# A change to a kernel

A Trainium2 kernel in raw Bass. Each change is traced through the code before it is run; then its result is given, and at the end why.

## The inputs

From the reference program:

~~~python
kernel_name = 'mk_seq_preln_d1_jaxref_r8_549cf1'
_drawn_inputs = setup_inputs
def setup_inputs(seed: int=0):
    np.random.seed(seed)
    _w = jnp.asarray
    def _L0_attn_setup():
        import jax, jax.numpy as jnp
        import numpy as np
        EPS = 1e-05
        HEADS = 16
        DIM_HEAD = 64
        SCALE = DIM_HEAD ** (-0.5)
        def _layernorm(x, g, b):
            mu = jnp.mean(x, axis=-1, keepdims=True)
            var = jnp.var(x, axis=-1, keepdims=True)
            return (x - mu) * jax.lax.rsqrt(var + EPS) * g + b
        key = jax.random.key(seed)
        ks = jax.random.split(key, 4)
        b, n, dim = (2, 256, 128)
        inner = HEADS * DIM_HEAD
        x = jax.random.normal(ks[0], (b, n, dim), dtype=jnp.float32)
        Wq = jax.random.normal(ks[1], (dim, inner), dtype=jnp.float32) * dim ** (-0.5)
        Wkv = jax.random.normal(ks[2], (dim, 2 * DIM_HEAD), dtype=jnp.float32) * dim ** (-0.5)
        Wo = jax.random.normal(ks[3], (inner, dim), dtype=jnp.float32) * inner ** (-0.5)
        return {'x': x, 'ln1_g': jnp.ones((dim,), jnp.float32), 'ln1_b': jnp.zeros((dim,), jnp.float32), 'Wq': Wq, 'Wkv': Wkv, 'Wo': Wo, 'ln2_g': jnp.ones((dim,), jnp.float32), 'ln2_b': jnp.zeros((dim,), jnp.float32)}
    _L0_attn_in = _L0_attn_setup()
    def _L0_ffn_setup():
        import jax, jax.numpy as jnp
        import numpy as np
        H = 128
        F = 512
        E = 8
        TOP_K = 2
        B, S = (1, 256)
        key = jax.random.key(seed)
        k0, k1, k2, k3 = jax.random.split(key, 4)
        hidden_states = jax.random.normal(k0, (B, S, H), dtype=jnp.float32)
        gate_w = jax.random.normal(k1, (E, H), dtype=jnp.float32) * 0.02
        gate_up_w = jax.random.normal(k2, (E, 2 * F, H), dtype=jnp.float32) * 0.02
        down_w = jax.random.normal(k3, (E, H, F), dtype=jnp.float32) * 0.02
        return {'hidden_states': hidden_states, 'gate_w': gate_w, 'gate_up_w': gate_up_w, 'down_w': down_w}
    _L0_ffn_in = _L0_ffn_setup()
    _d = {'L0_attn_x': _L0_attn_in['x'], 'L0_attn_ln1_g': _L0_attn_in['ln1_g'], 'L0_attn_ln1_b': _L0_attn_in['ln1_b'], 'L0_attn_Wq': _L0_attn_in['Wq'], 'L0_attn_Wkv': _L0_attn_in['Wkv'], 'L0_attn_Wo': _L0_attn_in['Wo'], 'L0_attn_ln2_g': _L0_attn_in['ln2_g'], 'L0_attn_ln2_b': _L0_attn_in['ln2_b'], 'L0_ffn_gate_w': _L0_ffn_in['gate_w'], 'L0_ffn_gate_up_w': _L0_ffn_in['gate_up_w'], 'L0_ffn_down_w': _L0_ffn_in['down_w']}
    _x0 = _d['L0_attn_x']
    _d['L0_attn_x'] = jax.random.normal(jax.random.fold_in(jax.random.key(seed), 1), (4, 512, 128), dtype=_x0.dtype)
    del _x0
    return _d
def setup_inputs(seed=0):
    import zlib
    import numpy as np
    out = dict(_drawn_inputs(seed))
    spreads = {'L0_attn_ln1_g': (1.0, 0.2),
     'L0_attn_ln1_b': (0.0, 0.1),
     'L0_attn_ln2_g': (1.0, 0.2),
     'L0_attn_ln2_b': (0.0, 0.1)}
    factors = {'L0_ffn_gate_w': 8.0, 'L0_ffn_gate_up_w': 8.0, 'L0_ffn_down_w': 8.0}
    for name, (base, spread) in spreads.items():
        noise = np.random.default_rng([zlib.crc32(name.encode()), seed]).standard_normal(out[name].shape)
        drawn = base * np.exp(spread * noise) if base else spread * noise
        out[name] = jnp.asarray(drawn.astype(out[name].dtype))
    for name, factor in factors.items():
        out[name] = (out[name] * factor).astype(out[name].dtype)
    return out
~~~

## The kernel

This version passes the check below. Parts that the changes do not touch are left out, as marked.

~~~python
from contextlib import ExitStack
import concourse.bass as bass
from concourse import mybir
F32 = mybir.dt.float32
F32R = mybir.dt.float32r
U32 = mybir.dt.uint32
ALU = mybir.AluOpType
ACT = mybir.ActivationFunctionType
AX_X = mybir.AxisListType.X
P = 128
HEADS = 16
DH = 64
EPS = 1e-5
UH = 8
UP = UH // 2
JT = 4
TOP_K = 2
Q_SLOTS = 12
SUM_SLOTS = 6
RAW_SLOTS = 5
def attention_schedule(units):
    slots, lead = UH * JT, MAX_LEAD
    placed = []
    def place(slot, order, kind, u, a):
        placed.append((slot, order, (kind, u, a)))
    for n, kind in enumerate(IN_STEPS):
        place(FIRST_V_AT if kind in ("V", "VC") else -1000 + n, 4, kind, 0, 0)
        for b in range(1, units // 2):
            place(2 * slots * (b - 1) + IN_AT[n] + (LATER if b == 1 else 0), 4, kind, b, 0)
    for b in range(units // 2 - 1):
        at, lag = (AFTER_AT, 2) if b < units // 2 - 2 else (LATE_AFTER_AT, 1)
        for n, kind in enumerate(AFTER_STEPS):
            place(2 * slots * (b + 1) + at[n], 4, kind, b, 0)
        for n in range(TOP_K * JT):
            place(2 * slots * (b + 1) + at[-2] + lag * n, 4.5, "SEND", b, n)
    for pair in range(units * UP):
        u, p = divmod(pair, UP)
        at = (-30, -13, *FIRST_Q_AT)[pair] if pair < 4 else 8 * pair - 19 - lead
        place(at, 3, "Q", u, p)
        place(at + 1, 3, "QHI", u, p)
        place(at + 1, 4, "QLO", u, p)
# ... lines 42 to 51 left out
        after = slots * (u + 1)
# ... lines 53 to 68 left out
                    place(start + 6 + c, 8, "NORM", u, pair)
                    place(max(start + 8 + c, after + HALF_AT[1]), 9, "OUT", u, pair)
    return [step for _, _, step in sorted(placed, key=lambda entry: entry[:2])]
MAX_LEAD = 6
IN_STEPS = ("STAT0", "APPLY0", "XT", "XL", "K", "KL", "V", "VC")
IN_AT = (5, 14, 18, 18, 21, 22, 25, 26)
AFTER_AT = (29, 30, 33, 43, 51, 52, 54, 54, 55, 57, 58, 60, 66, 68, 70)
LATE_AFTER_AT = (29, 30, 33, 41, 45, 47, 48, 48, 49, 50, 52, 54, 57, 59, 61)
PV_AT = (6, 8, 9, 11)
NORM_AT = (14, 17, 19, 22)
OUT_LAG = 5
RECIP_AT = (6, 7, 8, 10, 12)
SUM_AT = (-7, 5)
HALF_AT = (-9, 0)
FIRST_Q_AT = (-3, 3)
FIRST_SHIFT_AT = (-6, 2)
FIRST_V_AT = 5
LATER = 8
VECTOR_HEADS = (3, 5, 7)
def shifts(units):
    return [(0, 2), (2, 2)] + [(head, 4) for head in range(4, units * UH, 4)]
EXPERTS = 8
SLOT = P
ROW = P + 2
NOWHERE = 1 << 20
FIRST_TILES = 17
EARLY_WEIGHTS = 4
AFTER_STEPS = ("YT", "YSTAT", "YADD", "XSTAT", "XNORM", "X3T", "LOGIT", "CHOOSE0", "CHOOSE1", "CHOOSE2",
               "CHOOSE3", "CHOOSE4", "RANK", "PLACE", "LIST")
def kernel_body(nc, x, ln1_g, ln1_b, wq, wkv, wo, ln2_g, ln2_b, gate_wT, gate_upT, downT,
                              eye, head_rows, sum_rows, low_parts, lower, out):
    NB, S, D = x.shape
    T = NB * S
    TPB = S // P
    E = gate_wT.shape[1]
    F = gate_upT.shape[2] // 2
    FC = F // P
    UNITS = NB * HEADS // UH
    PAIRS = HEADS // 2
    SCALE = float(DH) ** -0.5
# ... lines 109 to 111 left out
    sorted_rows = nc.dram_tensor("sorted_rows", [(E + 1) * T, ROW], F32).ap()
    parts = nc.dram_tensor("parts", [TOP_K * T, P], F32).ap()
    NT = (TOP_K * T + E * (SLOT - 1)) // SLOT
    REST = NT - FIRST_TILES
    JS = T // SLOT
    assert FIRST_TILES * SLOT < TOP_K * (NB - 1) * S - E * (SLOT - 1) + SLOT
    LB = NB - 1
    FILLS = (E + 1) * T // S
# ... lines 120 to 123 left out
    with ExitStack() as whole:
        def sb(stack, name, shape, dt=F32):
            return stack.enter_context(nc.sbuf_tensor(name, shape, dt))
        def ps(stack, name, shape):
            return stack.enter_context(nc.psum_tensor(name, shape, F32))
        def sem(name):
            return whole.enter_context(nc.semaphore(name))
# ... lines 131 to 143 left out
        xr = sb(whole, "xr", [P, TOP_K, TPB, ROW])
        ids = sb(whole, "ids", [P, NB, TOP_K, TPB], U32)
        before = sb(whole, "before", [P, P])
# ... lines 147 to 149 left out
        places = sb(whole, "places", [P, REST])
# ... lines 151 to 153 left out
        tri = sb(whole, "tri", [P, E, E])
# ... lines 155 to 157 left out
        cmp = sb(whole, "cmp", [P, TPB, E, E])
# ... lines 159 to 168 left out
        more = sb(whole, "more", [P, E])
        more_upto = sb(whole, "more_upto", [P, E])
        begun = sb(whole, "begun", [P, E + 1])
        turned_from = sb(whole, "turned_from", [P, E])
        passed = sb(whole, "passed", [P, REST, E])
        tile_e = sb(whole, "tile_e", [P, REST])
        tile_j = sb(whole, "tile_j", [P, REST])
        tile_at = sb(whole, "tile_at", [P, 2, NT], U32)
        steps_more = sb(whole, "steps_more", [P, E, JS])
# ... lines 178 to 185 left out
        dve_own = sem("dve_own")
# ... lines 187 to 206 left out
        rows_sent = sem("rows_sent")
        tiles_ready = sem("tiles_ready")
        w_in = [sem(f"w_in{e}") for e in range(E)]
        down_mm = sem("down_mm")
        count = {"dve": 0, "pool": 0, "ln": 0, "ln_pool": 0, "ln_dve": 0}
        def link(dve, ins):
            ins.then_inc(dve_own, 1)
            count["dve"] += 1
            dve.wait_ge(dve_own, count["dve"])
        def link_pool(pool, ins):
            ins.then_inc(pool_own, 1)
            count["pool"] += 1
            pool.wait_ge(pool_own, count["pool"])
        norm_of = {"STAT0": xn_ready, "YSTAT": y_normed, "XSTAT": x3_ready}
        applied = [(norm_of[kind], b + 1) for kind, b, _ in
                   [*steps, *((kind, LB, 0) for kind in AFTER_STEPS)] if kind in norm_of]
        def ln_moments(dve, tile):
            if count["ln_dve"]:
                dve.wait_ge(ln_rstd, count["ln_dve"])
            count["ln_dve"] += 1
            for t in range(TPB):
                last = nc.vector.bn_stats(stats[:, t, :], tile[:, t, :])
            link(dve, last)
            for t in range(TPB):
                last = nc.vector.bn_aggr(moments[:, t, :], stats[:, t, :])
            last.then_inc(ln_stats, 1)
        def ln_rsqrt(pool, twice=False):
            scale, add = (1.0 + EPS, EPS * EPS) if twice else (1.0, EPS)
            count["ln_pool"] += 1
            pool.wait_ge(ln_stats, count["ln_pool"])
            if count["ln_pool"] >= 2:
                pool.wait_ge(*applied[count["ln_pool"] - 2])
            nc.gpsimd.tensor_scalar(neg_mean[:, :], moments[:, :, 0], -1.0, 1.0, ALU.mult, ALU.mult)
            link_pool(pool, nc.gpsimd.tensor_scalar(var_eps[:, :], moments[:, :, 1], scale, add, ALU.mult, ALU.add))
            link_pool(pool, nc.gpsimd.tensor_tensor(rstd[:, :], var_eps[:, :], minus_half[:, :], ALU.pow))
            nc.gpsimd.tensor_tensor(offset[:, :], neg_mean[:, :], rstd[:, :], ALU.mult).then_inc(ln_rstd, 1)
        def ln_apply(act, dst, src):
            count["ln"] += 1
            act.wait_ge(ln_rstd, count["ln"])
            for t in range(TPB):
                last = nc.scalar.activation(dst[:, t, :], src[:, t, :], ACT.Identity, bias=offset[:, t:t + 1],
                                            scale=rstd[:, t:t + 1])
            return last
        def after_bank_read(kind, b):
            return {"YT": (z_ready, b + 1), "X3T": (x3T_ready, b + 1), "LOGIT": (logit_less, b + 1),
                    "RANK": (rank_read, b + 1)}[kind]
        def after_tensor(pe, kind, b, bank):
            if kind == "YT":
                pe.wait_ge(y_ready, b + 1)
                for t in range(TPB):
                    last = nc.tensor.transpose(bank[:, t * P:(t + 1) * P], yT[:, t * P:(t + 1) * P], ident[:, :])
                last.then_inc(y_turned, 1)
            if kind == "X3T":
                pe.wait_ge(x3_ready, b + 1)
                for t in range(TPB):
                    last = nc.tensor.transpose(bank[:, t * P:(t + 1) * P], xr[:, 0, t, 0:P], ident[:, :])
                last.then_inc(x3_turned, 1)
            if kind == "LOGIT":
                pe.wait_ge(x3T_ready, b + 1)
                if b == 0:
                    pe.wait_ge(consts2_in, 64)
                for t in range(TPB):
                    last = nc.tensor.matmul(bank[:, t * E:(t + 1) * E], x3T[:, t * P:(t + 1) * P], gw[:, :],
                                            start=True, stop=True)
                last.then_inc(logit_mm, 1)
            if kind == "RANK":
                pe.wait_ge(picked_ready, b + 1)
                if b == 0:
                    pe.wait_ge(consts_set, 1)
                nc.tensor.matmul(bank[:, 0:TPB * E], before[:, :], picked[:, :, :].rearrange("p t e -> p (t e)"),
                                 start=True, stop=False)
                last = nc.tensor.matmul(bank[:, 0:TPB * E], ones[:, :],
                                        upto[:, 0:TPB, :].rearrange("p t e -> p (t e)"), start=False, stop=True)
                if b >= LB - 1:
                    last = nc.tensor.matmul(bank[:, TPB * E:(TPB + 1) * E], ones[:, :], upto[:, TPB, :], start=True,
                                            stop=True)
                last.then_inc(rank_mm, 1)
        def after_scalar(act, kind, b, bank):
            if kind == "YT":
                act.wait_ge(y_turned, b + 1)
                nc.scalar.activation(z[:, :, :], bank[:, :].rearrange("p (t d) -> p t d", d=P),
                                     ACT.Copy).then_inc(z_ready, 1)
            if kind == "YADD":
                ln_apply(act, z, z).then_inc(y_normed, 1)
            if kind == "XNORM":
                if b >= 1:
                    act.wait_ge(x3_turned, b)
                    act.wait_ge(x3_copied, b)
                    act.wait_ge(rows_sent, 16 * TOP_K * TPB * b)
                ln_apply(act, xr[:, 0, :, 0:P], x1[:, b * TPB:(b + 1) * TPB, :]).then_inc(x3_ready, 1)
            if kind == "X3T":
                act.wait_ge(x3_turned, b + 1)
                nc.scalar.activation(x3T[:, :], bank[:, :], ACT.Copy).then_inc(x3T_ready, 1)
                act.wait_ge(x3_ready, b + 1)
                nc.scalar.activation(xr[:, 1, :, 0:P], xr[:, 0, :, 0:P], ACT.Copy).then_inc(x3_copied, 1)
            if kind == "CHOOSE0":
                act.wait_ge(logit_less, b + 1)
                nc.scalar.activation(pr[:, :, :], pr[:, :, :], ACT.Exp).then_inc(prob_exp, 1)
        def after_gpsimd(pool, kind, b):
            if kind in ("YSTAT", "XSTAT"):
                ln_rsqrt(pool)
            if kind == "YADD":
# ... lines 309 to 314 left out
                link_pool(pool, nc.gpsimd.tensor_tensor(z[:, :, :], z[:, :, :],
                                                        b2[:, :].unsqueeze(1).broadcast_to([P, TPB, P]), ALU.add))
                nc.gpsimd.tensor_tensor(tiles, tiles, z[:, :, :], ALU.add).then_inc(y_added, 1)
            if kind == "PLACE":
                if b == 0:
                    pool.wait_ge(rows_filled, 16 * FILLS)
                else:
                    pool.wait_ge(rows_sent, 16 * TOP_K * TPB * b)
                link_pool(pool, nc.gpsimd.tensor_copy(xr[:, :, :, P + 1].bitcast(U32), ids[:, b, :, :]))
                pool.wait_ge(place_ready, b + 1)
                pool.wait_ge(x3_copied, b + 1)
        def send_rows(i):
            n, t = divmod(i, TPB)
            nc.gpsimd.indirect_dma_start(
                out=sorted_rows, out_offset=bass.IndirectOffsetOnAxis(ap=place_i[:, n, t:t + 1], axis=0),
                in_=xr[:, n, t, :], in_offset=None, bounds_check=E * T - 1,
                oob_is_err=False).then_inc(rows_sent, 16)
        def after_vector(dve, kind, b, bank):
            tiles = x1[:, b * TPB:(b + 1) * TPB, :]
# ... lines 334 to 339 left out
            if kind == "CHOOSE0":
# ... lines 341 to 343 left out
                nc.vector.tensor_tensor(pr[:, :, :], logits, most[:, :].unsqueeze(2).broadcast_to([P, TPB, E]),
                                        ALU.subtract).then_inc(logit_less, 1)
            if kind == "CHOOSE1":
                dve.wait_ge(prob_exp, b + 1)
# ... lines 348 to 361 left out
            if kind == "CHOOSE4":
# ... lines 363 to 371 left out
                    link(dve, nc.vector.memset(upto[:, 0, :], 0.0))
                for t in range(TPB):
                    last = nc.vector.tensor_tensor(upto[:, t + 1, :], upto[:, t, :], picked[:, t, :], ALU.add)
                    if t < TPB - 1:
                        link(dve, last)
                last.then_inc(picked_ready, 1)
                link(dve, nc.vector.tensor_tensor(of_pick[:, :, :, :], pick[:, :, :, :],
                                                  pr[:, :, :].unsqueeze(1).broadcast_to([P, TOP_K, TPB, E]), ALU.mult))
                link(dve, nc.vector.tensor_reduce(share[:, :, :], of_pick[:, :, :, :], AX_X, ALU.add))
                link(dve, nc.vector.tensor_tensor(most[:, :], share[:, 0, :], share[:, 1, :], ALU.add))
                link(dve, nc.vector.reciprocal(over[:, :], most[:, :]))
                nc.vector.tensor_tensor(xr[:, :, :, P], share[:, :, :],
                                        over[:, :].unsqueeze(1).broadcast_to([P, TOP_K, TPB]), ALU.mult)
# ... lines 385 to 397 left out
                dve.wait_ge(rank_read, b + 1)
                link(dve, nc.vector.tensor_tensor(of_pick[:, :, :, :], pick[:, :, :, :],
                                                  rank[:, :, :].unsqueeze(1).broadcast_to([P, TOP_K, TPB, E]),
                                                  ALU.mult))
                link(dve, nc.vector.tensor_reduce(place_f[:, :, :], of_pick[:, :, :, :], AX_X, ALU.add))
                nc.vector.tensor_copy(place_i[:, :, :], place_f[:, :, :]).then_inc(place_ready, 1)
            if kind == "LIST" and b >= LB - 1:
                list_tiles(dve, b == LB)
        def list_tiles(dve, rest):
            count = REST if rest else FIRST_TILES
            link(dve, nc.vector.tensor_reduce(more[:, :], steps_more[:, :, :], AX_X, ALU.add))
            if rest:
                link(dve, nc.vector.tensor_tensor(more[:, :], more[:, :], begun[:, 0:E], ALU.subtract))
            other = more[:, :].unsqueeze(1).broadcast_to([P, E, E])
            link(dve, nc.vector.tensor_tensor(cmp[:, 0, :, :], other, tri[:, :, :], ALU.mult))
            link(dve, nc.vector.tensor_reduce(more_upto[:, :], cmp[:, 0, :, :], AX_X, ALU.add))
            if not rest:
                link(dve, nc.vector.tensor_scalar(turned_from[:, :], more_upto[:, :], -1.0, float(FIRST_TILES), ALU.mult,
                                                  ALU.add))
                link(dve, nc.vector.scalar_tensor_tensor(out=begun[:, 0:E], in0=turned_from[:, :], scalar=0.0,
                                                         in1=more[:, :], op0=ALU.max, op1=ALU.min))
            link(dve, nc.vector.tensor_tensor(more_upto[:, :], more_upto[:, :], more[:, :], ALU.add))
            links = [P, count, E]
            link(dve, nc.vector.tensor_tensor(passed[:, 0:count, :], more_upto[:, :].unsqueeze(1).broadcast_to(links),
                                              places[:, 0:count].unsqueeze(2).broadcast_to(links), ALU.is_le))
            link(dve, nc.vector.tensor_reduce(tile_e[:, 0:count], passed[:, 0:count, :], AX_X, ALU.add))
            if rest:
                link(dve, nc.vector.tensor_tensor(turned_from[:, :], begun[:, 1:E + 1], begun[:, 0:E], ALU.subtract))
                link(dve, nc.vector.tensor_tensor(more[:, :], more[:, :], turned_from[:, :], ALU.subtract))
            link(dve, nc.vector.tensor_tensor(passed[:, 0:count, :], passed[:, 0:count, :],
                                              more[:, :].unsqueeze(1).broadcast_to(links), ALU.mult))
            link(dve, nc.vector.tensor_reduce(tile_j[:, 0:count], passed[:, 0:count, :], AX_X, ALU.add))
            link(dve, nc.vector.tensor_tensor(tile_j[:, 0:count], places[:, 0:count], tile_j[:, 0:count], ALU.subtract))
            if rest:
                link(dve, nc.vector.tensor_tensor(tile_j[:, 0:count], tile_j[:, 0:count],
                                                  begun[:, 0:1].broadcast_to([P, count]), ALU.add))
            link(dve, nc.vector.tensor_scalar(tile_j[:, 0:count], tile_j[:, 0:count], float(JS - 1), float(SLOT), ALU.min,
                                              ALU.mult))
            link(dve, nc.vector.scalar_tensor_tensor(out=tile_j[:, 0:count], in0=tile_e[:, 0:count], scalar=float(T),
                                                     in1=tile_j[:, 0:count], op0=ALU.mult, op1=ALU.add))
            link(dve, nc.vector.tensor_scalar(tile_e[:, 0:count], tile_e[:, 0:count], float(E - 1), None, ALU.min))
            at = slice(FIRST_TILES, NT) if rest else slice(0, FIRST_TILES)
            nc.vector.tensor_copy(tile_at[:, 0, at], tile_e[:, 0:count])
            nc.vector.tensor_copy(tile_at[:, 1, at], tile_j[:, 0:count]).then_inc(tiles_ready, 1)
        def raw_down(e):
            return raw_w[e][:, 2 * F:2 * F + FC * P].rearrange("p (c n) -> p c n", n=P)
        def load_expert(sp, e):
            sp.dma_start(raw_w[e][:, 0:2 * F], gate_upT[e]).then_inc(w_in[e], 16)
            sp.dma_start(raw_down(e), downT[e].rearrange("(c p) n -> p c n", p=P)).then_inc(w_in[e], 16)
        with ExitStack() as att:
# ... lines 448 to 501 left out
            def vector_sums(head):
                return head // UH == last_unit and head % UH in VECTOR_HEADS
# ... lines 504 to 506 left out
            def sums_done(eng, heads):
                eng.wait_ge(head_sum, sum(h < heads for h in gpsimd_heads))
                if any(h < heads for h in vector_heads):
                    eng.wait_ge(vec_sum, sum(h < heads for h in vector_heads))
            def recips(u, pair):
                return u + 1 + (u == last_unit and pair >= 2)
            def k_bank(b):
                return pv_ps if b == 0 else q_ps
            block = att.enter_context(nc.Block())
            @block.sync
            def _(sp):
                sp.dma_start(x1[:, 0:TPB, :], x_t[0]).then_inc(x1_in[0], 16)
                for dst, src in ((ident[:, :], eye), (gcol[:, :], ln1_g.rearrange("(p o) -> p o", o=1)),
                                 (bcol[:, :], ln1_b.rearrange("(p o) -> p o", o=1)),
                                 (hs_raw, head_rows), (sumsel[:, :, :], sum_rows), (low_rows[:, :], low_parts)):
                    sp.dma_start(dst, src).then_inc(consts_in, 16)
                sp.dma_start(wk_raw[:, 0:DH], wkv[:, 0:DH]).then_inc(wkv_in, 16)
                sp.dma_start(wk_raw[:, DH:P], wkv[:, 0:DH]).then_inc(wkv_in, 16)
                sp.dma_start(wv_raw, wkv[:, DH:2 * DH]).then_inc(wkv_in, 16)
                sp.dma_start(wq_raw, wq).then_inc(wq_in, 16)
                sp.dma_start(wof[:, :, :], wo.rearrange("(c p) n -> p c n", p=P)).then_inc(wo_in, 16)
                for b in range(1, NB):
                    sp.dma_start(x1[:, b * TPB:(b + 1) * TPB, :], x_t[b]).then_inc(x1_in[b], 16)
                for dst, src in ((g2[:, :], ln2_g.partition_broadcast(P)), (b2[:, :], ln2_b.partition_broadcast(P)),
                                 (gw[:, :], gate_wT), (tri[:, :, :], lower)):
                    sp.dma_start(dst, src).then_inc(consts2_in, 16)
                for kind, u, a in steps:
                    if kind == "SHIFT":
                        head, heads = shift_heads[u]
                        sp.wait_ge(mrow_ready, u + 1)
                        if head >= Q_SLOTS:
                            sp.wait_ge(score_mm, (head + heads - Q_SLOTS) * JT)
                        slot = head % Q_SLOTS
                        sp.dma_start(q_hm[DH:DH + 1, slot:slot + heads, :].bitcast(F32),
                                     mrow[0:heads, u % 2, :].bitcast(F32)).then_inc(mrow_in[u % 2], 16)
                        if u == 0:
                            sp.wait_ge(blank_set, 1)
                        for n in range(4 * u, min(4 * u + 4, FILLS)):
                            sp.dma_start(sorted_rows[n * S:(n + 1) * S, :].rearrange("(p r) c -> p r c", r=TPB),
                                         blank[:, :, :]).then_inc(rows_filled, 16)
                    if kind == "V" and u == NB - 1:
                        for e in range(EARLY_WEIGHTS):
                            load_expert(sp, e)
            @block.gpsimd
            def _(pool):
                nc.gpsimd.memset(minus_half[:, :], -0.5).then_inc(half_set, 1)
                pool.wait_ge(half_set, 1)
                def split(raw_ap, high, low, done):
                    link_pool(pool, nc.gpsimd.tensor_scalar(high, raw_ap, 1.0, 1.0, ALU.mult, ALU.mult))
                    nc.gpsimd.tensor_tensor(low, raw_ap, high.bitcast(F32), ALU.subtract).then_inc(done, 1)
                def set_constants(pool):
                    link_pool(pool, nc.gpsimd.memset(blank[:, :, :], 0.0))
# ... lines 559 to 758 left out
                def product(dst, wh, wl, mh, ml, start, stop):
                    nc.tensor.matmul(dst, wh, mh, start=start, stop=False, skip_group_check=True)
                    nc.tensor.matmul(dst, wl, mh, start=False, stop=False, skip_group_check=True)
                    return nc.tensor.matmul(dst, wh, ml, start=False, stop=stop, skip_group_check=True)
                def bank_read(kind, u, a):
                    if kind in AFTER_STEPS:
                        return after_bank_read(kind, u)
                    return {"XT": (xnT_sb, u + 1), "K": (kl_ready, u + 1), "V": (v_ready, u + 1),
                            "Q": (q_lo, 2 * (u * UP + a + 1)), "SHIFT": (mrow_ready, u + 1)}[kind]
# ... lines 768 to 887 left out
        with ExitStack() as moe:
            GU, DN = 2 * F, FC * 2 * P
# ... lines 890 to 893 left out
            EOW = 4
# ... lines 895 to 905 left out
            SHARED = NT - (GU + FC * P + ROW - 1) // ROW
# ... lines 907 to 915 left out
                hl_ready low_ready eow_ready out_ready out_sent""".split()
            (wh_ready, wl_ready, wd_ready, xt_mm, xeh_ready, xel_ready, gate_mm, up_mm, gelu_done, ha_ready, ht_mm, hh_ready,
             hl_ready, low_ready, eow_ready, out_ready, out_sent) = [sem(n) for n in names]
            xs_in = [sem(f"xs_in{k}") for k in range(NT)]
            parts_sent = [sem(f"parts_sent{n}") for n in range(EOW)]
            parts_in = [sem(f"parts_in{b}") for b in range(NB)]
            BETWEEN = {"LOGIT": 0, "CHOOSE0": 0, "CHOOSE1": 1, "CHOOSE2": 2, "CHOOSE3": 3, "CHOOSE4": 4, "RANK": 6,
                       "PLACE": 7, "LIST": 8}
            BEFORE = [kind for kind in AFTER_STEPS if kind not in BETWEEN]
            SEND_AT = 8
            def between(k):
                return [kind for kind in AFTER_STEPS if BETWEEN.get(kind) == k]
            def sent(eng, k):
                eng.wait_ge(parts_sent[k % EOW], 16 * (k // EOW + 1))
            block2 = moe.enter_context(nc.Block())
            @block2.sync
            def _(sp):
                def load_rows(k):
                    at = sp.value_load(tile_at[0:1, 1, k:k + 1], min_val=0, max_val=(E + 1) * T - SLOT)
                    sp.dma_start(xs[:, k, :], sorted_rows[bass.ds(at, SLOT), :]).then_inc(xs_in[k], 16)
                for e in range(EARLY_WEIGHTS, E):
                    load_expert(sp, e)
                sp.wait_ge(tiles_ready, 1)
                sp.wait_ge(rows_sent, 16 * TOP_K * TPB * LB)
                for k in range(FIRST_TILES):
                    load_rows(k)
                sp.wait_ge(tiles_ready, 2)
                sp.wait_ge(rows_sent, 16 * TOP_K * TPB * NB)
                sp.wait_ge(wl_ready, E)
                sp.wait_ge(wd_ready, E)
                for k in range(FIRST_TILES, NT):
                    load_rows(k)
                for k in range(NT - EOW, NT):
                    sent(sp, k)
                for b in range(NB):
                    for n in range(TOP_K):
                        sp.dma_start(part_in[:, b, n, :, :], parts[n * T + b * S:n * T + (b + 1) * S, :].rearrange(
                            "(p t) d -> p t d", t=TPB)).then_inc(parts_in[b], 16)
                for b in range(NB):
                    sp.wait_ge(out_ready, b + 1)
                    sp.dma_start(out_t[b], x1[:, b * TPB:(b + 1) * TPB, :]).then_inc(out_sent, 16)
                sp.wait_ge(out_sent, 16 * NB)
            @block2.gpsimd
            def _(pool):
                def low_down(e):
                    pool.wait_ge(wh_ready, 2 * e + 2)
                    nc.gpsimd.tensor_tensor(wd_parts[:, e, :, 1, :], raw_down(e), wd_parts[:, e, :, 0, :].bitcast(F32),
                                            ALU.subtract).then_inc(wd_ready, 1)
                def send(k):
                    pool.wait_ge(eow_ready, k + 1)
                    nc.gpsimd.indirect_dma_start(
                        out=parts, out_offset=bass.IndirectOffsetOnAxis(ap=xs[:, k, P + 1:P + 2].bitcast(U32), axis=0),
                        in_=eow[:, k % EOW, :], in_offset=None, bounds_check=TOP_K * T - 1,
                        oob_is_err=False).then_inc(parts_sent[k % EOW], 16)
                for kind in BEFORE:
                    after_gpsimd(pool, kind, LB)
                    if kind == "YSTAT":
                        low_down(0)
                    if kind == "YADD":
                        low_down(1)
                for e in range(2, E):
                    low_down(e)
                for k in range(NT + 3):
                    for kind in between(k):
                        after_gpsimd(pool, kind, LB)
                    if 0 <= k - SEND_AT < TOP_K * TPB // 2:
                        for i in range(2):
                            send_rows(2 * (k - SEND_AT) + i)
                    if k >= 3:
                        send(k - 3)
            @block2.vector
            def _(dve):
                def low_gate_up(e):
                    cols = slice(e * GU, (e + 1) * GU)
                    dve.wait_ge(wh_ready, 2 * e + 1)
                    nc.vector.tensor_tensor(wl[:, cols], raw_w[e][:, 0:GU], wh[:, cols].bitcast(F32),
                                            ALU.subtract).then_inc(wl_ready, 1)
                def x_low(k):
                    dve.wait_ge(xeh_ready, k + 1)
                    if k >= 2:
                        dve.wait_ge(up_mm, k - 1)
                    nc.vector.tensor_tensor(xel[:, k % 2, :], xt_ps[:, :], xeh[:, k % 2, :].bitcast(F32),
                                            ALU.subtract).then_inc(xel_ready, 1)
                def hidden(k):
                    dve.wait_ge(gelu_done, k + 1)
                    dve.wait_ge(up_mm, k + 1)
                    if k >= 2:
                        dve.wait_ge(ht_mm, k - 1)
                    nc.vector.tensor_tensor(ha[:, k % 2, :], up_ps[:, k % 2, :], gl[:, k % 2, :],
                                            ALU.mult).then_inc(ha_ready, 1)
                def low_part(k):
                    dve.wait_ge(hh_ready, k + 1)
                    nc.vector.tensor_tensor(hl[:, k % 2, :], ht_ps[:, :], hh[:, k % 2, :].bitcast(F32),
                                            ALU.subtract).then_inc(hl_ready, 1)
                def weigh(k):
                    dve.wait_ge(low_ready, k + 1)
                    if k >= EOW:
                        sent(dve, k - EOW)
                    nc.vector.scalar_tensor_tensor(out=eow[:, k % EOW, :], in0=down_ps[:, 0, :],
                                                   scalar=xs[:, k, P:P + 1], in1=low[:, k % 2, :], op0=ALU.mult,
                                                   op1=ALU.add).then_inc(eow_ready, 1)
                for kind in BEFORE:
                    after_vector(dve, kind, LB, bank)
                    if kind == "YSTAT":
                        for e in range(4):
                            low_gate_up(e)
                for e in range(4, E):
                    low_gate_up(e)
                x_low(0)
                for k in range(NT + 3):
                    for kind in between(k):
                        after_vector(dve, kind, LB, bank)
                    if 0 <= k - 3:
                        weigh(k - 3)
                    if k + 1 < NT:
                        x_low(k + 1)
                    if k < NT:
                        hidden(k)
                    if 0 <= k - 1 < NT:
                        low_part(k - 1)
                for b in range(NB):
                    tiles = x1[:, b * TPB:(b + 1) * TPB, :]
                    dve.wait_ge(parts_in[b], 32)
                    link(dve, nc.vector.tensor_tensor(tiles, tiles, part_in[:, b, 0, :, :], ALU.add))
                    nc.vector.tensor_tensor(tiles, tiles, part_in[:, b, 1, :, :], ALU.add).then_inc(out_ready, 1)
            @block2.scalar
            def _(act):
                def high_weights(e):
                    gate_up = slice(e * GU, (e + 1) * GU)
                    act.wait_ge(w_in[e], 32)
                    nc.scalar.activation(wh[:, gate_up], raw_w[e][:, 0:GU], ACT.Copy).then_inc(wh_ready, 1)
                    nc.scalar.activation(wd_parts[:, e, :, 0, :], raw_down(e), ACT.Copy).then_inc(wh_ready, 1)
                def x_high(k):
                    act.wait_ge(xt_mm, k + 1)
                    if k >= 2:
                        act.wait_ge(up_mm, k - 1)
                    nc.scalar.activation(xeh[:, k % 2, :], xt_ps[:, :], ACT.Copy).then_inc(xeh_ready, 1)
                def gelu(k):
                    act.wait_ge(gate_mm, k + 1)
                    if k >= 2:
                        act.wait_ge(ha_ready, k - 1)
                    nc.scalar.activation(gl[:, k % 2, :], gate_ps[:, k % 2, :], ACT.Gelu).then_inc(gelu_done, 1)
                def high_part(k):
                    act.wait_ge(ht_mm, k + 1)
                    if k >= 2:
                        act.wait_ge(down_mm, k - 1)
                    nc.scalar.activation(hh[:, k % 2, :], ht_ps[:, :], ACT.Copy).then_inc(hh_ready, 1)
                def weigh_low(k):
                    act.wait_ge(down_mm, k + 1)
                    if k >= 2:
                        act.wait_ge(eow_ready, k - 1)
                    nc.scalar.activation(low[:, k % 2, :], down_ps[:, 1, :], ACT.Copy,
                                         scale=xs[:, k, P:P + 1]).then_inc(low_ready, 1)
                for kind in BEFORE:
                    after_scalar(act, kind, LB, bank)
                    if kind == "YT":
                        for e in range(3):
                            high_weights(e)
                    if kind == "YADD":
                        for e in range(3, 7):
                            high_weights(e)
                high_weights(7)
                x_high(0)
                for k in range(NT + 3):
                    for kind in between(k):
                        after_scalar(act, kind, LB, bank)
                    if 0 <= k - 3:
                        weigh_low(k - 3)
                    if k + 1 < NT:
                        x_high(k + 1)
                    if k < NT:
                        gelu(k)
                    if 0 <= k - 1 < NT:
                        high_part(k - 1)
            @block2.tensor
            def _(pe):
                def turn_in(k):
                    pe.wait_ge(xs_in[k], 16)
                    if k >= 1:
                        pe.wait_ge(xel_ready, k)
                    nc.tensor.transpose(xt_ps[:, :], xs[:, k, 0:P], ident[:, :]).then_inc(xt_mm, 1)
                def weights(k, of_each, first, width):
                    return bass.ds(tile_expert[k] * of_each + first, width)
                def times(dst, k, first):
                    cols = weights(k, GU, first, F)
                    nc.tensor.matmul(dst, xeh[:, k % 2, :], wh[:, cols], start=True, stop=False)
                    nc.tensor.matmul(dst, xeh[:, k % 2, :], wl[:, cols], start=False, stop=False)
                    return nc.tensor.matmul(dst, xel[:, k % 2, :], wh[:, cols], start=False, stop=True)
                def turn_hidden(k):
                    pe.wait_ge(ha_ready, k + 1)
                    if k >= 1:
                        pe.wait_ge(hl_ready, k)
                    for c in range(FC):
                        part = slice(c * P, (c + 1) * P)
                        last = nc.tensor.transpose(ht_ps[:, part], ha[:, k % 2, part], ident[:, :])
                    last.then_inc(ht_mm, 1)
# ... lines 1112 to 1123 left out
                    last.then_inc(down_mm, 1)
                def step(kind):
                    if kind in ("X3T", "LOGIT", "RANK"):
                        pe.wait_ge(*after_bank_read({"X3T": "YT", "LOGIT": "X3T", "RANK": "LOGIT"}[kind], LB))
                    after_tensor(pe, kind, LB, bank)
                for kind in BEFORE:
                    step(kind)
                tile_expert = []
                turn_in(0)
                for k in range(NT + 2):
                    if k + 1 < NT:
                        turn_in(k + 1)
                    if k < NT:
                        if k in (0, FIRST_TILES):
                            pe.wait_ge(tiles_ready, 1 if k == 0 else 2)
                        if k == 0:
                            pe.wait_ge(wl_ready, E)
# ... lines 1141 to 1167 left out
    for rest in (0, 2):
# ... lines 1169 to 1173 left out
def kernel(**inputs):
# ... lines 1175 to 1178 left out
    def plain(name):
        return _np.ascontiguousarray(inputs[name])
    def turned(name, *axes):
        return _np.ascontiguousarray(_np.transpose(_np.asarray(inputs[name]), axes))
# ... lines 1183 to 1191 left out
    for name, a in data.items():
        arrays[f"in_{name}"] = a
        args.append(nc.dram_tensor(f"in_{name}", a.shape, _mybir.dt.from_np(a.dtype), kind="ExternalInput").ap())
    out = nc.dram_tensor("out_0", data["x"].shape, F32, kind="ExternalOutput").ap()
# ... lines 1196 to 1199 left out
~~~

## The check

Each version is built for the chip and then run in the instruction-level simulator with its race detector on. The run must end, and the outputs must be finite and agree with the reference within bounds. A version can fail by a data race, a semaphore race, a deadlock, NaN or inf, wrong values, a read of memory that it has not written, or a refusal by the build. The simulator fills memory that was never written with NaN and refuses most reads of bytes that still belong to an earlier tile.

## Change 1, to the kernel above

~~~diff
--- before.py
+++ after.py
@@ -32,7 +32,7 @@
         for n, kind in enumerate(AFTER_STEPS):
             place(2 * slots * (b + 1) + at[n], 4, kind, b, 0)
         for n in range(TOP_K * JT):
-            place(2 * slots * (b + 1) + at[-2] + lag * n, 4.5, "SEND", b, n)
+            place(2 * slots * (b + 1) + at[AFTER_STEPS.index("PLACE")] + lag * n, 4.5, "SEND", b, n)
     for pair in range(units * UP):
         u, p = divmod(pair, UP)
         at = (-30, -13, *FIRST_Q_AT)[pair] if pair < 4 else 8 * pair - 19 - lead
@@ -72,8 +72,8 @@
 MAX_LEAD = 6
 IN_STEPS = ("STAT0", "APPLY0", "XT", "XL", "K", "KL", "V", "VC")
 IN_AT = (5, 14, 18, 18, 21, 22, 25, 26)
-AFTER_AT = (29, 30, 33, 43, 51, 52, 54, 54, 55, 57, 58, 60, 66, 68, 70)
-LATE_AFTER_AT = (29, 30, 33, 41, 45, 47, 48, 48, 49, 50, 52, 54, 57, 59, 61)
+AFTER_AT = (29, 30, 33, 43, 51, 52, 54, 54, 55, 57, 58, 60, 61, 66, 68, 70, 71, 72)
+LATE_AFTER_AT = (29, 30, 33, 41, 45, 47, 48, 48, 49, 50, 52, 54, 55, 57, 59, 61, 62, 63)
 PV_AT = (6, 8, 9, 11)
 NORM_AT = (14, 17, 19, 22)
 OUT_LAG = 5
@@ -94,7 +94,7 @@
 FIRST_TILES = 17
 EARLY_WEIGHTS = 4
 AFTER_STEPS = ("YT", "YSTAT", "YADD", "XSTAT", "XNORM", "X3T", "LOGIT", "CHOOSE0", "CHOOSE1", "CHOOSE2",
-               "CHOOSE3", "CHOOSE4", "RANK", "PLACE", "LIST")
+               "CHOOSE3", "CHOOSE4", "CHOOSE5", "RANK", "PLACE", "LIST0", "LIST1", "LIST2")
 def kernel_body(nc, x, ln1_g, ln1_b, wq, wkv, wo, ln2_g, ln2_b, gate_wT, gate_upT, downT,
                               eye, head_rows, sum_rows, low_parts, lower, out):
     NB, S, D = x.shape
@@ -375,6 +375,7 @@
                     if t < TPB - 1:
                         link(dve, last)
                 last.then_inc(picked_ready, 1)
+            if kind == "CHOOSE5":
                 link(dve, nc.vector.tensor_tensor(of_pick[:, :, :, :], pick[:, :, :, :],
                                                   pr[:, :, :].unsqueeze(1).broadcast_to([P, TOP_K, TPB, E]), ALU.mult))
                 link(dve, nc.vector.tensor_reduce(share[:, :, :], of_pick[:, :, :, :], AX_X, ALU.add))
@@ -401,44 +402,47 @@
                                                   ALU.mult))
                 link(dve, nc.vector.tensor_reduce(place_f[:, :, :], of_pick[:, :, :, :], AX_X, ALU.add))
                 nc.vector.tensor_copy(place_i[:, :, :], place_f[:, :, :]).then_inc(place_ready, 1)
-            if kind == "LIST" and b >= LB - 1:
-                list_tiles(dve, b == LB)
-        def list_tiles(dve, rest):
+            if kind in ("LIST0", "LIST1", "LIST2") and b >= LB - 1:
+                list_tiles(dve, kind, b == LB)
+        def list_tiles(dve, kind, rest):
             count = REST if rest else FIRST_TILES
-            link(dve, nc.vector.tensor_reduce(more[:, :], steps_more[:, :, :], AX_X, ALU.add))
-            if rest:
-                link(dve, nc.vector.tensor_tensor(more[:, :], more[:, :], begun[:, 0:E], ALU.subtract))
-            other = more[:, :].unsqueeze(1).broadcast_to([P, E, E])
-            link(dve, nc.vector.tensor_tensor(cmp[:, 0, :, :], other, tri[:, :, :], ALU.mult))
-            link(dve, nc.vector.tensor_reduce(more_upto[:, :], cmp[:, 0, :, :], AX_X, ALU.add))
-            if not rest:
-                link(dve, nc.vector.tensor_scalar(turned_from[:, :], more_upto[:, :], -1.0, float(FIRST_TILES), ALU.mult,
-                                                  ALU.add))
-                link(dve, nc.vector.scalar_tensor_tensor(out=begun[:, 0:E], in0=turned_from[:, :], scalar=0.0,
-                                                         in1=more[:, :], op0=ALU.max, op1=ALU.min))
-            link(dve, nc.vector.tensor_tensor(more_upto[:, :], more_upto[:, :], more[:, :], ALU.add))
             links = [P, count, E]
-            link(dve, nc.vector.tensor_tensor(passed[:, 0:count, :], more_upto[:, :].unsqueeze(1).broadcast_to(links),
-                                              places[:, 0:count].unsqueeze(2).broadcast_to(links), ALU.is_le))
-            link(dve, nc.vector.tensor_reduce(tile_e[:, 0:count], passed[:, 0:count, :], AX_X, ALU.add))
-            if rest:
-                link(dve, nc.vector.tensor_tensor(turned_from[:, :], begun[:, 1:E + 1], begun[:, 0:E], ALU.subtract))
-                link(dve, nc.vector.tensor_tensor(more[:, :], more[:, :], turned_from[:, :], ALU.subtract))
-            link(dve, nc.vector.tensor_tensor(passed[:, 0:count, :], passed[:, 0:count, :],
-                                              more[:, :].unsqueeze(1).broadcast_to(links), ALU.mult))
-            link(dve, nc.vector.tensor_reduce(tile_j[:, 0:count], passed[:, 0:count, :], AX_X, ALU.add))
-            link(dve, nc.vector.tensor_tensor(tile_j[:, 0:count], places[:, 0:count], tile_j[:, 0:count], ALU.subtract))
-            if rest:
-                link(dve, nc.vector.tensor_tensor(tile_j[:, 0:count], tile_j[:, 0:count],
-                                                  begun[:, 0:1].broadcast_to([P, count]), ALU.add))
-            link(dve, nc.vector.tensor_scalar(tile_j[:, 0:count], tile_j[:, 0:count], float(JS - 1), float(SLOT), ALU.min,
-                                              ALU.mult))
-            link(dve, nc.vector.scalar_tensor_tensor(out=tile_j[:, 0:count], in0=tile_e[:, 0:count], scalar=float(T),
-                                                     in1=tile_j[:, 0:count], op0=ALU.mult, op1=ALU.add))
-            link(dve, nc.vector.tensor_scalar(tile_e[:, 0:count], tile_e[:, 0:count], float(E - 1), None, ALU.min))
-            at = slice(FIRST_TILES, NT) if rest else slice(0, FIRST_TILES)
-            nc.vector.tensor_copy(tile_at[:, 0, at], tile_e[:, 0:count])
-            nc.vector.tensor_copy(tile_at[:, 1, at], tile_j[:, 0:count]).then_inc(tiles_ready, 1)
+            if kind == "LIST0":
+                link(dve, nc.vector.tensor_reduce(more[:, :], steps_more[:, :, :], AX_X, ALU.add))
+                if rest:
+                    link(dve, nc.vector.tensor_tensor(more[:, :], more[:, :], begun[:, 0:E], ALU.subtract))
+                other = more[:, :].unsqueeze(1).broadcast_to([P, E, E])
+                link(dve, nc.vector.tensor_tensor(cmp[:, 0, :, :], other, tri[:, :, :], ALU.mult))
+                link(dve, nc.vector.tensor_reduce(more_upto[:, :], cmp[:, 0, :, :], AX_X, ALU.add))
+                if not rest:
+                    link(dve, nc.vector.tensor_scalar(turned_from[:, :], more_upto[:, :], -1.0, float(FIRST_TILES), ALU.mult,
+                                                      ALU.add))
+                    link(dve, nc.vector.scalar_tensor_tensor(out=begun[:, 0:E], in0=turned_from[:, :], scalar=0.0,
+                                                             in1=more[:, :], op0=ALU.max, op1=ALU.min))
+                link(dve, nc.vector.tensor_tensor(more_upto[:, :], more_upto[:, :], more[:, :], ALU.add))
+            if kind == "LIST1":
+                link(dve, nc.vector.tensor_tensor(passed[:, 0:count, :], more_upto[:, :].unsqueeze(1).broadcast_to(links),
+                                                  places[:, 0:count].unsqueeze(2).broadcast_to(links), ALU.is_le))
+                link(dve, nc.vector.tensor_reduce(tile_e[:, 0:count], passed[:, 0:count, :], AX_X, ALU.add))
+                if rest:
+                    link(dve, nc.vector.tensor_tensor(turned_from[:, :], begun[:, 1:E + 1], begun[:, 0:E], ALU.subtract))
+                    link(dve, nc.vector.tensor_tensor(more[:, :], more[:, :], turned_from[:, :], ALU.subtract))
+            if kind == "LIST2":
+                link(dve, nc.vector.tensor_tensor(passed[:, 0:count, :], passed[:, 0:count, :],
+                                                  more[:, :].unsqueeze(1).broadcast_to(links), ALU.mult))
+                link(dve, nc.vector.tensor_reduce(tile_j[:, 0:count], passed[:, 0:count, :], AX_X, ALU.add))
+                link(dve, nc.vector.tensor_tensor(tile_j[:, 0:count], places[:, 0:count], tile_j[:, 0:count], ALU.subtract))
+                if rest:
+                    link(dve, nc.vector.tensor_tensor(tile_j[:, 0:count], tile_j[:, 0:count],
+                                                      begun[:, 0:1].broadcast_to([P, count]), ALU.add))
+                link(dve, nc.vector.tensor_scalar(tile_j[:, 0:count], tile_j[:, 0:count], float(JS - 1), float(SLOT), ALU.min,
+                                                  ALU.mult))
+                link(dve, nc.vector.scalar_tensor_tensor(out=tile_j[:, 0:count], in0=tile_e[:, 0:count], scalar=float(T),
+                                                         in1=tile_j[:, 0:count], op0=ALU.mult, op1=ALU.add))
+                link(dve, nc.vector.tensor_scalar(tile_e[:, 0:count], tile_e[:, 0:count], float(E - 1), None, ALU.min))
+                at = slice(FIRST_TILES, NT) if rest else slice(0, FIRST_TILES)
+                nc.vector.tensor_copy(tile_at[:, 0, at], tile_e[:, 0:count])
+                nc.vector.tensor_copy(tile_at[:, 1, at], tile_j[:, 0:count]).then_inc(tiles_ready, 1)
         def raw_down(e):
             return raw_w[e][:, 2 * F:2 * F + FC * P].rearrange("p (c n) -> p c n", n=P)
         def load_expert(sp, e):
@@ -919,8 +923,8 @@
             xs_in = [sem(f"xs_in{k}") for k in range(NT)]
             parts_sent = [sem(f"parts_sent{n}") for n in range(EOW)]
             parts_in = [sem(f"parts_in{b}") for b in range(NB)]
-            BETWEEN = {"LOGIT": 0, "CHOOSE0": 0, "CHOOSE1": 1, "CHOOSE2": 2, "CHOOSE3": 3, "CHOOSE4": 4, "RANK": 6,
-                       "PLACE": 7, "LIST": 8}
+            BETWEEN = {"LOGIT": 0, "CHOOSE0": 1, "CHOOSE1": 2, "CHOOSE2": 3, "CHOOSE3": 4, "CHOOSE4": 5, "CHOOSE5": 7,
+                       "RANK": 5, "PLACE": 6, "LIST0": 8, "LIST1": 9, "LIST2": 10}
             BEFORE = [kind for kind in AFTER_STEPS if kind not in BETWEEN]
             SEND_AT = 8
             def between(k):
@@ -933,11 +937,13 @@
                 def load_rows(k):
                     at = sp.value_load(tile_at[0:1, 1, k:k + 1], min_val=0, max_val=(E + 1) * T - SLOT)
                     sp.dma_start(xs[:, k, :], sorted_rows[bass.ds(at, SLOT), :]).then_inc(xs_in[k], 16)
+                sp.wait_ge(tiles_ready, 1)
+                sp.wait_ge(rows_sent, 16 * TOP_K * TPB * LB)
+                for k in range(2):
+                    load_rows(k)
                 for e in range(EARLY_WEIGHTS, E):
                     load_expert(sp, e)
-                sp.wait_ge(tiles_ready, 1)
-                sp.wait_ge(rows_sent, 16 * TOP_K * TPB * LB)
-                for k in range(FIRST_TILES):
+                for k in range(2, FIRST_TILES):
                     load_rows(k)
                 sp.wait_ge(tiles_ready, 2)
                 sp.wait_ge(rows_sent, 16 * TOP_K * TPB * NB)
@@ -1023,8 +1029,6 @@
                     low_gate_up(e)
                 x_low(0)
                 for k in range(NT + 3):
-                    for kind in between(k):
-                        after_vector(dve, kind, LB, bank)
                     if 0 <= k - 3:
                         weigh(k - 3)
                     if k + 1 < NT:
@@ -1033,6 +1037,8 @@
                         hidden(k)
                     if 0 <= k - 1 < NT:
                         low_part(k - 1)
+                    for kind in between(k):
+                        after_vector(dve, kind, LB, bank)
                 for b in range(NB):
                     tiles = x1[:, b * TPB:(b + 1) * TPB, :]
                     dve.wait_ge(parts_in[b], 32)
@@ -1067,6 +1073,9 @@
                     nc.scalar.activation(low[:, k % 2, :], down_ps[:, 1, :], ACT.Copy,
                                          scale=xs[:, k, P:P + 1]).then_inc(low_ready, 1)
                 for kind in BEFORE:
+                    if kind == "X3T":
+                        high_weights(7)
+                        x_high(0)
                     after_scalar(act, kind, LB, bank)
                     if kind == "YT":
                         for e in range(3):
@@ -1074,11 +1083,7 @@
                     if kind == "YADD":
                         for e in range(3, 7):
                             high_weights(e)
-                high_weights(7)
-                x_high(0)
                 for k in range(NT + 3):
-                    for kind in between(k):
-                        after_scalar(act, kind, LB, bank)
                     if 0 <= k - 3:
                         weigh_low(k - 3)
                     if k + 1 < NT:
@@ -1087,6 +1092,8 @@
                         gelu(k)
                     if 0 <= k - 1 < NT:
                         high_part(k - 1)
+                    for kind in between(k):
+                        after_scalar(act, kind, LB, bank)
             @block2.tensor
             def _(pe):
                 def turn_in(k):
@@ -1127,9 +1134,10 @@
                         pe.wait_ge(*after_bank_read({"X3T": "YT", "LOGIT": "X3T", "RANK": "LOGIT"}[kind], LB))
                     after_tensor(pe, kind, LB, bank)
                 for kind in BEFORE:
+                    if kind == "X3T":
+                        turn_in(0)
                     step(kind)
                 tile_expert = []
-                turn_in(0)
                 for k in range(NT + 2):
                     if k + 1 < NT:
                         turn_in(k + 1)
~~~

### Trace

1. Hunks in order.
- `attention_schedule`: SEND base `at[-2]` becomes `at[AFTER_STEPS.index("PLACE")]`.
- `AFTER_AT`, `LATE_AFTER_AT` and `AFTER_STEPS` grow to 18 entries: CHOOSE5, LIST0 to LIST2.
- `after_vector`: the tail of CHOOSE4 (`of_pick`, `share`, `most`, `over`, `xr[:, :, :, P]`) becomes CHOOSE5.
- `list_tiles` is cut in three; same instructions.
- `BETWEEN` renumbered.
- Sync: `load_rows(0..1)` (`xs`, `xs_in`) go before `load_expert(4..7)`.
- Vector and Scalar: the `between(k)` steps move to the end of trip k.
- Scalar: `high_weights(7)`, `x_high(0)` move before X3T. Tensor: `turn_in(0)` moves before X3T.

2. Sizes: NB=4, LB=3, T=2048, TPB=4, E=8, NT=(4096+1016)//128=39, REST=22. PLACE has index 14; `AFTER_AT[14]`=68 and `LATE_AFTER_AT[14]`=59, the old `at[-2]` values. Both tuples hold 18 entries for 18 steps. In the attention phase CHOOSE5 sits at 61 (late 55), after CHOOSE4 at 60 (54) and before RANK at 66 (57). The order of the after-steps on Vector for batches 0 to 2 is therefore unchanged, and LIST0 to LIST2 follow in order at 61, 62, 63 for b=2.

3. Splitting at CHOOSE5. It reads `pick` and `pr`, written in earlier Vector steps; the printed instruction before the cut writes `upto` only. In the attention phase, among the after-steps, CHOOSE5's neighbour before is that `upto` add, as in the old text. `list_tiles`: LIST0 and LIST1 end with `link`, so LIST1's read of `more_upto` and LIST2's read of `passed` and `more` follow a `dve_own` wait. For b=3 the trips 8, 9, 10 keep the order. `tiles_ready` reaches 2 at the end of Vector trip 10; Tensor needs it at k=17 and `turn_in(17)` at k=16, so it comes in time.

4. Last batch on Vector, by `between(k)`, which walks `AFTER_STEPS` order: trip 1 CHOOSE0, 2 CHOOSE1, 3 CHOOSE2, 4 CHOOSE3, 5 CHOOSE4 then RANK, 6 PLACE, 7 CHOOSE5, 8 to 10 LIST. CHOOSE5 now comes after PLACE. Before, the write of `xr[:, :, :, P]` preceded RANK and PLACE on Vector, and `place_ready` was raised by a later Vector instruction with linked ones between.

5. Who reads `xr[:, :, :, P]`? `send_rows(i)`: `in_=xr[:, n, t, :]`, all ROW=130 columns, column 128 included. GpSimd loop: trip 6 runs PLACE, which waits `rows_sent` ≥ 16·8·3=384, `place_ready` ≥ 4 and `x3_copied` ≥ 4. Trips 8 to 11 run `send_rows(0,1)`, `(2,3)`, `(4,5)`, `(6,7)`, each before `send(k - 3)` of its trip. `send_rows` has no wait of its own. Does any wait of GpSimd ahead of `send_rows(0)` cover CHOOSE5's write?

6. GpSimd's waits before `send_rows(0)` at trip 8: `place_ready` ≥ 4 is raised in Vector trip 6, before CHOOSE5. `send(k-3)` at trips 3 to 7 waits `eow_ready` ≥ 1..5. The last, `send(4)` at trip 7, needs `weigh(4)`, which Vector issues at the start of its trip 7, as `weigh(k - 3)` now stands before `between(k)`. CHOOSE5 is at the end of trip 7, behind `weigh(4)`, `x_low(8)`, `hidden(7)`, `low_part(6)`. `x3_copied` comes from Scalar's X3T, before the loop. The printed `after_gpsimd` has no branch for CHOOSE5 or LIST0; its unprinted lines lie inside YADD. The write itself, `tensor_tensor(xr[:, :, :, P], share, over...)`, carries no `then_inc` in the printed line.

7. So after `send(4)` GpSimd goes straight to `send_rows(0)` and `send_rows(1)`, which read `xr[:, 0, 0, :]` and `xr[:, 0, 1, :]`. Vector at that time may still be waiting on `xeh_ready`, `gelu_done` or `hh_ready` in trip 7 and has five linked instructions to run before the write. No chain runs from the write to the two DMAs, and none from their `rows_sent` increments back to the write: Vector's printed code never waits on `rows_sent`, and the one wait of another engine for more than 384, Sync's, stands behind `tiles_ready` ≥ 2, which Vector raises only in trip 10. The first `eow_ready` raised after CHOOSE5 is 6, from `weigh(5)` in trip 8, waited for by `send(5)` after `send_rows(0,1)`. The pair is unordered on every schedule: a Vector SBUF write against a DMA read of the same bytes. The stale value would be batch 2's share, finite, so no unwritten read arises.

8. `of_pick` reuse: PLACE (trip 6) writes and reduces it with links, then CHOOSE5 (trip 7) overwrites it; the reduce into `place_f` is linked, which closes that hazard. Lines 385 to 397 (the head of PLACE) are left out; whether they use `share` or `most` is not shown.

9. Deadlock over trip 5? Tensor runs `turn_in(k+1)` at the top of trip k; its `between` call is in the left-out lines 1141 to 1167. Vector trip 5 needs `xeh_ready` ≥ 7 (`turn_in(6)`, top of Tensor trip 5), `up_mm` ≥ 6 and `hh_ready` ≥ 5 before CHOOSE4 raises `picked_ready` 4, for which Tensor's RANK at k=5 waits. If Tensor's step stood before its gate and up products of trip 5, `hidden(5)` and RANK would form a cycle; if after them and after `turn_hidden(4)`, none. The position is unprinted, so this stays open. LOGIT at k=0 needs only `x3T_ready` 4 from the prologue. CHOOSE0: Vector raises `logit_less` at the end of trip 1, Scalar waits at the end of its trip 1, and Vector's trip 1 needs only `x_high(2)`, `gelu(1)`, `high_part(0)`, all earlier in Scalar's trip 1.

10. Prologue. Tensor: YT, `turn_in(0)`, X3T. `turn_in(0)` needs `xs_in[0]`, from Sync after `tiles_ready` ≥ 1 and `rows_sent` ≥ 384, both produced in the attention phase. Scalar: XNORM, `high_weights(7)` (`w_in[7]` ≥ 32, issued after two row loads), `x_high(0)` (`xt_mm` ≥ 1), X3T. `wh_ready` order stays 0..7. `high_weights(3..6)` need loads that Sync issues after waits independent of this block. No cycle forms. `xt_ps` and `bank` are separate names; `turn_in(1)` still waits `xel_ready` ≥ 1. Whether `xs[:, 0:2]` shares bytes with anything (`SHARED`) is unprinted; the old code loaded those rows under the same two waits while experts 4 to 7 were in flight, and only k ≥ 17 waits for `wl_ready` and `wd_ready`.

11. Weighing. No new memory, operands or semaphores, so a build refusal is unlikely. The race of step 7 follows from printed lines alone and does not depend on timing. The cycle of step 9 would come earlier, at trip 5, but needs one particular placement in unprinted lines and is only possible. Wrong weights for eight-row-group sends 0 and 1 of batch 3 would show only after the detector has reported. The forecast is a data race on `xr[:, 0, 0:2, P]` between CHOOSE5's write and `send_rows(0)`.

Verdict before the run: it fails with a data race (chance of passing: 6 in 100).

### Result

The version failed with a data race.

~~~text
RaceCondition: Single-core race (core 0)
WRITE(xr) without proper synchronization with prior op READ(xr) that updates rows_sent to 400, but this WRITE only waited on rows_sent >= 384. The prior op is SDMA packets on SWDGE queue 0 (qPoolDynamic) engines 0,1,2,3,4,5,6,7,8,9,10,11,12,13,14,15 (#29 on engine 0).
Prior Instruction I-6166 :  PL DMACopy out=[dt.float32@sorted_rows_set:[[130, 18432], [1, 130]]] in=[dt.float32@xr_set:[[1040, 128], [1, 130]], dt.uint32@place_i_set:[[8, 128], [1, 1]], R[Pool_val_16383_6164]] queue=qPoolDynamic mode=Copy oob_is_err=False cce_op=AluOpType.bypass single_packet=False ant_dge_precooked=False  update:S[rows_sent]+=16
Current Instruction I-6496 : DVE TensorTensor wait:S[dve_own]>=122 out=[dt.float32@xr_set+128:[[1040, 128], [130, 8]]] in=[dt.float32@share_set:[[8, 128], [1, 8]], dt.float32@over_set:[[4, 128], [0, 2], [1, 4]]] op=AluOpType.mult 
~~~

## Trying a fix

Step 7 found this. I-6496 is CHOOSE5's write of `xr[:, :, :, P]`; I-6166 is a batch 3 `send_rows` DMA, raising `rows_sent` from 384 to 400. `"CHOOSE5": 7` set it off. Trip 6 puts the write before PLACE's `place_ready`, for which GpSimd already waits.

~~~diff
--- before.py
+++ after.py
@@ -924,5 +924,5 @@
             parts_sent = [sem(f"parts_sent{n}") for n in range(EOW)]
             parts_in = [sem(f"parts_in{b}") for b in range(NB)]
-            BETWEEN = {"LOGIT": 0, "CHOOSE0": 1, "CHOOSE1": 2, "CHOOSE2": 3, "CHOOSE3": 4, "CHOOSE4": 5, "CHOOSE5": 7,
+            BETWEEN = {"LOGIT": 0, "CHOOSE0": 1, "CHOOSE1": 2, "CHOOSE2": 3, "CHOOSE3": 4, "CHOOSE4": 5, "CHOOSE5": 6,
                        "RANK": 5, "PLACE": 6, "LIST0": 8, "LIST1": 9, "LIST2": 10}
             BEFORE = [kind for kind in AFTER_STEPS if kind not in BETWEEN]
~~~

`between(6)` follows `AFTER_STEPS`, so Vector runs CHOOSE5, then PLACE, whose linked operations end in `place_ready` 4. GpSimd waits for it before every batch 3 send. CHOOSE5 adds no cross-engine wait, and its reduce of `of_pick` is linked before PLACE overwrites it. It still follows RANK, which likely leaves `pick` and `pr` alone. A second fault hidden behind this race is the main risk. Chance of passing: 88 in 100.

The patched version passed the check.

The pass confirms that CHOOSE5 in trip 6, ahead of PLACE, orders the weight write before batch 3's sends; the patched version was not run on a chip. The patch cures the fault. In trip 6 the write also comes before `weigh(4)` of trip 7, so `eow_ready` 5, for which `send(4)` waits ahead of `send_rows(0)`, orders it as well. The patch gives up PLACE's head start over CHOOSE5. `SEND_AT = 9` is another place to mend (not run): `send(5)` would then wait for `eow_ready` 6 first. That RANK leaves `pick` and `pr` alone was a guess.

## Why change 1 failed

The rule comes from the code: `send_rows` has no wait of its own, and the weight write has no increment. With the waits and increments that this kernel has, batch 3's sends can be ordered after it only through a later Vector increment for which GpSimd waits before `send_rows(0)`. With the sends at trip 8 the last of these are `place_ready` 4, from PLACE in trip 6, and `eow_ready` 5, from `weigh(4)` in trip 7. The write must come before at least one of them on Vector, and at the end of trip 7 it came after both. The original kernel had the write inside CHOOSE4, ahead of RANK and PLACE.

A chip would be exposed too: the Trainium skill, "Trainium Architecture — The Big Picture", states that engines synchronize only through semaphores, so rows could leave with stale expert weights (not run).

The trace in hindsight. Steps 4 to 7 decided it: `place_ready` 4 and `eow_ready` 5 both precede CHOOSE5's write.

Step 7, "five linked instructions to run before the write", is false: there are four (`of_pick`, `share`, `most`, `over`). Step 11 puts `xr[:, 0, 0:2, P]` against `send_rows(0)`; that send reads only `xr[:, 0, 0, :]`. Its "eight-row-group sends" is false too: each `send_rows` call sends 128 rows, one per partition.

Step 3's "neighbour before is that `upto` add" counts the after-steps alone; what else Vector runs between them rests on left-out schedule lines. Its "written in earlier Vector steps" is incomplete for `pr`: Scalar's `ACT.Exp` in CHOOSE0 rewrites it, and Vector waits for `prob_exp` in CHOOSE1.

Step 9's possible cycle is settled: in the failing run Vector reached the end of trip 7, past RANK at trip 5. The patched version leaves RANK at 5 and ran to the end.

To carry over. When a step is split and its parts are given new trips, check each write that has no increment of its own: at least one increment for which its readers on other engines wait before they read, directly or through another engine (here `place_ready` 4 or `eow_ready` 5), must still come after it, on a later compute instruction or a drain of the writing engine and not on a bare nop, or a new wait or barrier must order them.
